# A change to a kernel

A Trainium2 kernel in raw Bass. Each change is traced through the code before it is run; then its result is given, and at the end why.

## The inputs

From the reference program:

~~~python
kernel_name = 'mk_xattn_ffn_d1_seqx_r4_3b9cda'
~~~

The reference program's inputs, by name, type and shape:

~~~text
x: float32 [8, 256, 512]
ctx_2048: float32 [8, 256, 512]
mask_Bx1x2048_fk1: float32 [8, 1, 512]
L0_xattn_Wq: float32 [256, 256]
L0_xattn_bq: float32 [256]
L0_xattn_Wk: float32 [256, 256]
L0_xattn_bk: float32 [256]
L0_xattn_Wv: float32 [256, 256]
L0_xattn_bv: float32 [256]
L0_ffn_router_w: float32 [8, 512]
L0_ffn_shared_gate: float32 [352, 512]
L0_ffn_shared_up: float32 [352, 512]
L0_ffn_shared_down: float32 [512, 352]
L0_ffn_w_gate: float32 [8, 352, 512]
L0_ffn_w_up: float32 [8, 352, 512]
L0_ffn_w_down: float32 [8, 512, 352]
~~~

## The kernel

This version passes the check below. Parts that the changes do not touch are left out, as marked.

~~~python
import concourse.bass as bass
from concourse import mybir
from contextlib import ExitStack
F32 = mybir.dt.float32
BF = mybir.dt.bfloat16
HF = mybir.dt.float16
U32 = mybir.dt.uint32
I32 = mybir.dt.int32
ALU = mybir.AluOpType
ACT = mybir.ActivationFunctionType
AX = mybir.AxisListType
B = 8
T = 512
NU = 16
NG = 32
NE = 8
NTILE = 39
NP = 20
NPRE = 3
NX = 53
QP = (0, 1, 0)
KP = (0, 0, 1)
NK = 55
IT = 1 / 8
IW = (128, 128, 96)
class Queue:
    def __init__(self):
        self.items = []
    def at(self, when, emit):
        self.items.append((when, len(self.items), emit))
    def run(self, eng):
        for _, _, emit in sorted(self.items, key=lambda x: x[:2]):
            emit(eng)
class Chain:
    def __init__(self, sem):
        self.sem, self.n = sem, 0
    def step(self, eng, ins):
        ins.then_inc(self.sem, 1)
# ... lines 39 to 45 stand in the diff
    recs = nc.dram_tensor("scr_recs", (NU, 128, 32), F32, kind="Internal").ap()
    xs = nc.dram_tensor("scr_xs", (256 * NP, T), BF, kind="Internal").ap()
    ys = nc.dram_tensor("scr_ys", (128 * NTILE, T), BF, kind="Internal").ap()
    stack = ExitStack()
    with stack:
        def sb(name, shape, dt):
            return stack.enter_context(nc.sbuf_tensor(name, shape, dt))
        def sem(name):
            return stack.enter_context(nc.semaphore(name))
        X = sb("X", [128, 16, T], F32)
        ident = sb("ident", [128, 128], F32)
        identb = sb("identb", [128, 128], BF)
        SW = sb("SW", [128, 4384], F32)
        sgw = SW[:, 0:1440].rearrange("p (k i) -> p k i", k=4)
        suw = SW[:, 1440:2848].rearrange("p (k i) -> p k i", k=4)
        sdw = SW[:, 2848:4384].rearrange("p (k i) -> p k i", k=3)
        YB0 = sb("YB0", [128, 8, T], BF)
        BIG = sb("BIG", [128, 8, 4352], BF)
        big = BIG[:, :, :].rearrange("p e n -> p (e n)")
        QK = big[:, 0:12288].bitcast(HF).rearrange("p (a b c d) -> p a b c d", a=3, b=2, c=4)
        identh = big[:, 12288:12416].bitcast(HF)
        SQ = big[:, 13312:15360].bitcast(F32).rearrange("p (a t) -> p a t", a=2)
        SQW = big[:, 15360:17408].bitcast(F32).rearrange("p (i k c) -> p i k c", i=2, k=2)
        OO = big[:, 17408:17664].bitcast(F32)
        late = big[:, 24576:34816].bitcast(F32)
        VT = late[:, 0:4096].rearrange("p (a b c d) -> p a b c d", a=2, b=4, c=16)
        FB = late[:, 4096:5120].rearrange("p (a t) -> p a t", a=2)
        E = sb("E", [128, 4, 4, T], F32)
        CT = sb("CT", [128, 2, 2, T], F32)
        XN = sb("XN", [128, 2, 2, T], F32)
        WP = sb("WP", [128, 3072], F32)
        WQ = WP[:, 0:1536].rearrange("p (a b c) -> p a b c", a=3, b=2)
        PT = WP[:, 1536:2560].bitcast(HF).rearrange("p (a b c) -> p a b c", a=2, b=2)
        ML = sb("ML", [128, 2, 4, T], F32)
        MB, U, A = ML[:, 0, 0:2, :], ML[:, 0, 2:4, :], ML[:, 1, 0:2, :]
        RB, T1 = ML[:, 1, 2, :], ML[:, 1, 3, :]
        bvB = sb("bvB", [128, 256], F32)
        bqkc = sb("bqkc", [128, 4], F32)
        smc = sb("smc", [128, 32], F32)
        TM = sb("TM", [128, B, 32], F32)
# ... lines 86 to 92 left out
        NMP = sb("NMP", [128, 2, 4, 8], HF)
        NT = sb("NT", [8, 2, T], HF)
# ... lines 95 to 109 left out
        PS = stack.enter_context(nc.psum_tensor("PS", [128, 8, T], F32))
# ... lines 111 to 114 left out
        ZP = ef[:, 1664:1760].bitcast(HF).rearrange("p (r k t) -> p r k t", r=2, k=3)
# ... lines 116 to 120 left out
        HS = WP[:, 0:2048].rearrange("p (r a n) -> p r a n", r=2, a=2)
        HS2 = ML[:, 1, :, :]
        H2 = (3, 0, 1, 2)
        at = [2944]
        def table(shape, dt=F32, rows=128):
            n = 1
            for k in shape:
                n *= k
            v = late[0:rows, at[0]:at[0] + n]
            at[0] += n
            if dt is not F32:
                v = v.bitcast(dt)
            return v if len(shape) == 1 else v.rearrange("p (a b) -> p a b", a=shape[0])
        LG = table([T], rows=8)
        LT, LE = table([4, 8]), table([4, 8])
        LM, LS = table([4]), table([4])
        EQ = table([4, 8])
        OH = [table([16, 8]), table([16, 8])]
        MM, PF, TT, S0, S1, PO = (table([16, 8]) for _ in range(6))
        CM = late[:, at[0] - 512:at[0] - 512 + 8 * NTILE].rearrange("p (a b) -> p a b", b=8)
        NI = table([8], I32)
        TC, I0, I1, BX = (table([8]) for _ in range(4))
        SF = table([16])
        EF = table([NTILE])
        tri, ones = table([128]), table([128])
        rv = rev8[:, :].rearrange("p (o a) -> p o a", o=1).broadcast_to([128, 4, 8])
        cf = CT[:, :, :, :].rearrange("p a b n -> p (a b n)").bitcast(BF)
        xf = XN[:, :, :, :].rearrange("p a b n -> p (a b n)").bitcast(BF)
        XS = [cf[:, 1024 * i:1024 * i + 1024].rearrange("p (a n) -> p a n", a=2) for i in range(2)]
        XT = [cf[:, 2048 + 1024 * i:3072 + 1024 * i].rearrange("p (k n) -> p k n", k=4) for i in range(2)]
        YS = [xf[:, 1024 * i:1024 * i + 1024].rearrange("p (a n) -> p a n", a=2) for i in range(2)]
        HT = [xf[:, 2048 + 768 * i:2816 + 768 * i].rearrange("p (k n) -> p k n", k=3) for i in range(2)]
        HE = E[:, 2, 0, 0:384].bitcast(BF).rearrange("p (a n) -> p a n", a=2)
        GB = E[:, 0, 0:4, :].rearrange("p a t -> p (a t)").bitcast(BF).rearrange("p (a t) -> p a t", a=8)
        def qb(u):
            return (u % 3 - 1) % 3
        s = {n: sem(n) for n in (
# ... lines 158 to 164 stand in the diff
        s_ct = [sem(f"ct{i}") for i in range(2)]
        s_mb = [sem(f"mb{i}") for i in range(2)]
        s_pw = [sem(f"pw{i}") for i in range(2)]
        s_ld = [sem(f"ld{i}") for i in range(3)]
# ... lines 169 to 175 stand in the diff
        pe, act, dve, pool, sp = (Queue() for _ in range(5))
        dch, pch = Chain(s["dch"]), Chain(s["pch"])
        ring, mring = [], []
        for g in range(NG):
            for st in range(4):
                for jj in range(2):
                    ring.append((g / 2 + (st + .5 * jj) * IT, ("x", g, st, jj)))
                    for a in range(2):
                        mring.append((g / 2 - 1 + (st + .1 + .5 * jj + .01 * a) * IT, ("s", g, st, jj, a)))
            ring.append((g / 2 - 1 + 5.75 * IT, ("n", g)))
        for w in range(NU):
            ring += [(w - 3 + 3.75 * IT, ("q", w, 0)), (w - 3 + 4.75 * IT, ("q", w, 1)),
                     (w - 3 + 6.75 * IT, ("k", w, 0)), (w - 3 + 7.75 * IT, ("k", w, 1))]
            mring += [(w - 2 + .75 * IT, ("v", w, 0)), (w - 2 + 2.75 * IT, ("v", w, 1))]
        mring.append((-3 + 3.6 * IT, ("w",)))
        for b in range(B):
            mring.append((2 * b - 3 + 3.7 * IT if b == 0 else 2 * b - 4 + 5.8 * IT, ("f", b)))
        ring.sort()
        mring.sort()
        zi = {name: i for i, (_, name) in enumerate(ring)}
        yi = {name: i for i, (_, name) in enumerate(mring)}
        when_at = {name: t for t, name in ring + mring}
        NRING, NMX = len(ring), len(mring)
        def slot(name):
            return 3 + 2 * (zi[name] % 2)
        def take_slot(e, name):
            if zi[name] >= 2:
                e.wait_ge(s["rc"], zi[name] - 1)
        def take_bank(e, name):
            if yi[name] >= 3:
                e.wait_ge(s["mc"], yi[name] - 2)
        def load_x(b):
            return lambda e: e.dma_start(X[:, 2 * b:2 * b + 2, :], x[b].rearrange("(o p) t -> p o t", p=128))\
                .then_inc(s_x[b], 16)
        def load_source(e, b):
            e.dma_start(CT[:, b % 2, :, :], ctx[b].rearrange("(o p) t -> p o t", p=128)).then_inc(s_ct[b % 2], 16)
        def load_mask(e, b):
            e.dma_start(MB[:, b % 2, :], mask[b:b + 1, :].broadcast_to([128, T])).then_inc(s_mb[b % 2], 16)
# ... lines 214 to 217 left out
        def sp_setup(e):
# ... lines 219 to 226 left out
            e.dma_start(bvB[:, :], bv.broadcast_to([128, 256])).then_inc(s["cst"], 16)
# ... lines 228 to 230 left out
            def f(e):
                if i == 0:
                    e.wait_ge(s["fz"], 1)
                e.dma_start(xs[256 * i:256 * i + 256].rearrange("(a p) t -> p a t", p=128), YB0[:, 0:2, :])\
                    .then_inc(s["fill"], 16)
            return f
        for i in range(NP):
            sp.at(3.27 + .5 * i, fill_slots(i))
        def load_tm(e):
            m8 = mask.rearrange("b (c t) -> b c t", t=32)
            for b in range(B):
                e.dma_start(TM[:, b, :], m8[b:b + 1].broadcast_to([8, 16, 32])).then_inc(s["tm"], 16)
        sp.at(0.3, load_tm)
        for b in range(2, B):
            sp.at(2 * b - 6 + .02, load_x(b))
# ... lines 246 to 249 left out
        sp.at(10.02, load_shared)
        sp.at(-20, sp_setup)
# ... lines 252 to 255 left out
        def pool_setup(e):
# ... lines 257 to 259 left out
            e.memset(OO, 1.0).then_inc(s["oo"], 1)
            e.memset(zero[:, :], 0.0)
            e.memset(identh, 0.0).then_inc(s["id"], 1)
            e.wait_ge(s["id"], 1)
            e.affine_select(out=identh, in_=identh, compare_op=ALU.not_equal, fill=1.0, base=0,
                            pattern=[[-1, 128]], channel_multiplier=1).then_inc(s["id"], 1)
            e.memset(ident[:, :], 0.0).then_inc(s["id"], 1)
            e.wait_ge(s["id"], 3)
            e.affine_select(out=ident[:, :], in_=ident[:, :], compare_op=ALU.not_equal, fill=1.0, base=0,
                            pattern=[[-1, 128]], channel_multiplier=1).then_inc(s["id"], 1)
            e.memset(identb[:, :], 0.0).then_inc(s["id"], 1)
            e.wait_ge(s["id"], 5)
            e.affine_select(out=identb[:, :], in_=identb[:, :], compare_op=ALU.not_equal, fill=1.0, base=0,
                            pattern=[[-1, 128]], channel_multiplier=1).then_inc(s["id"], 1)
            e.iota(iotai[:, :], [[1, NTILE]], base=0, channel_multiplier=0).then_inc(s["id"], 1)
            e.wait_ge(s["id"], 7)
            e.tensor_copy(iotaf[:, :], iotai[:, :]).then_inc(s["id"], 1)
            e.wait_ge(s["id"], 8)
            e.tensor_scalar(rev8[:, :], iotaf[:, 0:8], -1.0, 8.0, ALU.mult, ALU.add).then_inc(s["id"], 1)
            e.memset(VT[:, :, :, :, 16:32], 1.0).then_inc(s["vt1"], 1)
            e.memset(YB0[:, 0:2, :], 0.0).then_inc(s["fz"], 1)
        pool.at(-20, pool_setup)
        def aux_store(e):
            e.wait_ge(s["ax"], 1)
            def q_row(r, p, k):
                e.dma_start(auxq[:, r, :].rearrange("b (c t) -> b c t", t=32), ZP[:, p, k, :]).then_inc(s["axw"], 16)
            def k_row(r, p):
                e.dma_start(auxk[:, r, :].rearrange("b (c t) -> b c t", t=32), ZP[:, p, 2, :]).then_inc(s["axw"], 16)
            q_row(0, 0, 0)
            q_row(1, 1, 0)
            q_row(2, 0, 1)
            q_row(3, 1, 1)
            q_row(4, 0, 1)
            k_row(2, 0)
            k_row(3, 0)
            k_row(4, 1)
            e.dma_start(auxk[:, 0:2, :].rearrange("b r t -> b (r t)"), ef[0:8, 0:512].bitcast(HF))\
                .then_inc(s["axw"], 16)
# ... lines 298 to 316 stand in the diff
            e.wait_ge(s["msk"], 16)
            e.tensor_scalar(Z[:, 0, :], MK[:, :], -1.0, 32000.0, ALU.add, ALU.mult)
            e.tensor_scalar(Z[:, 1, :], MK[:, :], 32000.0, None, ALU.mult)
            dch.step(e, e.tensor_scalar(Z[:, 2, :], MK[:, :], -1.0, 32000.0, ALU.add, ALU.mult))
            dch.step(e, e.tensor_copy(ZP[:, 0, :, :], Z[:, :, :]))
            e.tensor_tensor(ZP[:, 1, :, :], Z[:, :, :], ZP[:, 0, :, :], ALU.subtract).then_inc(s["ax"], 1)
        dve.at(-10.8, dve_aux)
        def norm(n, tA, tP, tB, tN):
            k = 2 if n < 8 else 4
            x0 = 2 * n if n < 8 else 4 * (n - 8)
            def stage_a(e):
                if n < 8:
                    e.wait_ge(s_x[n], 16)
                else:
                    e.wait_ge(s["a"], 4 * (n - 7))
                if n:
                    e.wait_ge(s["lnB"], n)
                for i in range(k):
                    dch.step(e, e.bn_stats(ST6[:, i, :], X[:, x0 + i, :]))
                for i in range(k):
                    ins = e.bn_aggr(MV[:, i, :], ST6[:, i, :])
                dch.step(e, ins)
                e.tensor_scalar(VE[:, 0:k], MV[:, 0:k, 1], 1e-5, None, ALU.add).then_inc(s["lnA"], 1)
            def stage_p(e):
                e.wait_ge(s["lnA"], n + 1)
                if n:
                    e.wait_ge(s["lnB"], n)
                e.tensor_tensor(R0[:, 0:k], VE[:, 0:k], mhalf[:, 0:k], ALU.pow).then_inc(s["lnP"], 1)
            def stage_b(e):
                e.wait_ge(s["lnP"], n + 1)
                if n >= 2:
                    e.wait_ge(s["xn"], n - 1)
                r, t, rr = R0[:, 0:k], RT[:, 0:k], RR[:, n % 2, 0:k]
                dch.step(e, e.tensor_tensor(t, r, r, ALU.mult))
                dch.step(e, e.tensor_tensor(t, t, VE[:, 0:k], ALU.mult))
                dch.step(e, e.tensor_scalar(t, t, -0.5, 1.5, ALU.mult, ALU.add))
                dch.step(e, e.tensor_tensor(rr, r, t, ALU.mult))
                e.scalar_tensor_tensor(NMR[:, n % 2, 0:k], MV[:, 0:k, 0], -1.0, rr, ALU.mult, ALU.mult)\
                    .then_inc(s["lnB"], 1)
            def normalise(e):
                e.wait_ge(s["lnB"], n + 1)
                if n < 8:
                    if n >= 2:
                        e.wait_ge(s["rp"], zi["q", 2 * n - 3, 1] + 1)
                    dst = XN[:, n % 2, :, :]
                else:
# ... lines 363 to 366 left out
                    elif n == 8:
                        e.wait_ge(s["mp"], yi["v", 15, 1] + 1)
                        e.wait_ge(s["rp"], zi["k", 15, 1] + 1)
                    else:
                        e.wait_ge(s["rp"], zi["q", 15, 1] + 1)
# ... lines 372 to 381 left out
        def weight_norms():
            name = ("w",)
            bank = yi[name] % 3
            def squares(e):
# ... lines 386 to 388 left out
                e.activation(SQW[:, 1, :, :], WQ[:, 1, :, :], ACT.Square).then_inc(s["sw2"], 1)
            act.at(-15, squares)
            def mm(e):
                e.wait_ge(s["sw2"], 1)
                e.wait_ge(s["oo"], 1)
# ... lines 394 to 398 left out
                ins.then_inc(s["mp"], 1)
            pe.at(when_at[name], mm)
            def fetch(e):
                e.wait_ge(s["mp"], yi[name] + 1)
                dch.step(e, e.tensor_copy(NQK, PS[:, bank, 0:4]))
                e.tensor_tensor(BB, bqkc[:, :], bqkc[:, :], ALU.mult)
                e.tensor_scalar(NQK[:, 0:2], NQK[:, 0:2], 131072.0, None, ALU.mult).then_inc(s["mc"], 1)
            dve.at(when_at[name] + DA, fetch)
            def base_q(e):
                e.wait_ge(s["mc"], yi[name] + 1)
                pch.step(e, e.tensor_scalar(BB, BB, 512.0, None, ALU.mult))
                pch.step(e, e.tensor_tensor(IQ, NQK[:, 0:2], BB[:, 0:2], ALU.add))
# ... lines 411 to 414 left out
        def balance(b):
# ... lines 416 to 418 left out
            def squares(e):
                e.wait_ge(s_ct[b % 2], 16 * (b // 2 + 1))
                if b >= 2:
                    e.wait_ge(s["mp"], yi["f", b - 2] + 1)
# ... lines 423 to 425 left out
                ins.then_inc(s["sqa"], 1)
            act.at(-14 if b == 0 else when_at[name] - 1.2 * IT, squares)
            def mm(e):
                take_bank(e, name)
                e.wait_ge(s["sqa"], b + 1)
                for kt in range(2):
                    ins = e.matmul(PS[:, bank, 0:1], OO, SQA[:, b % 2, kt:kt + 1], start=(kt == 0), stop=(kt == 1))
                ins.then_inc(s["mp"], 1)
            pe.at(when_at[name], mm)
            def fetch(e):
                e.wait_ge(s["mp"], yi[name] + 1)
                if b:
                    e.wait_ge(s["krd"], b)
                e.tensor_tensor(KN, NQK[:, 2:4], PS[:, bank, 0:1].broadcast_to([128, 2]), ALU.mult)\
                    .then_inc(s["mc"], 1)
            dve.at(when_at[name] + DA, fetch)
            def ratio(e):
                e.wait_ge(s["mc"], yi[name] + 1)
                if b >= 2:
                    e.wait_ge(s["rc"], zi["k", 2 * b - 3, 1] + 1)
                pch.step(e, e.tensor_tensor(KN, KN, BB[:, 2:4], ALU.add))
                pch.step(e, e.tensor_scalar(KN, KN, 1e-30, None, ALU.max))
                pch.step(e, e.tensor_tensor(KN, KN, PW[:, 2:4], ALU.pow))
                e.tensor_tensor(r8, KN, IQ, ALU.mult).then_inc(s["krd"], 1)
            pool.at(when_at[name] + .31 * IT, ratio)
            def invert(e):
                e.wait_ge(s["krd"], b + 1)
                e.reciprocal(sk, r8).then_inc(s["krr"], 1)
            dve.at(when_at[name] + .6 * IT, invert)
            def columns(e):
                e.wait_ge(s["krr"], b + 1)
                e.tensor_tensor(bq, bqkc[:, 0:2], r8, ALU.mult)
                pch.step(e, e.tensor_scalar(sk, sk, 256.0, None, ALU.mult))
                e.tensor_tensor(bk, bqkc[:, 2:4], sk, ALU.mult).then_inc(s["bal"], 1)
            pool.at(when_at[name] + .32 * IT, columns)
        def project_qk(w, i):
            b, o = w // 2, w % 2
            def half(h):
                name = ("qk"[i], w, h)
                cols = slice(256 * h, 256 * h + 256)
                def mm(e):
# ... lines 467 to 474 left out
                    for kt in range(2):
                        src = XN[:, b % 2, kt, cols] if i == 0 else CT[:, b % 2, kt, cols]
                        ins = e.matmul(PS[:, slot(name), 0:256], WQ[:, i, kt, 128 * o:128 * o + 128], src,
                                       start=(kt == 0), stop=(kt == 1))
                    ins.then_inc(s["rp"], 1)
                pe.at(when_at[name], mm)
                def evac(e):
                    e.wait_ge(s["rp"], zi[name] + 1)
                    e.wait_ge(s["bal"], b + 1)
                    if w and h == 0:
                        e.wait_ge(s["fr%d" % i], w)
                    e.activation(FB[:, i, cols], PS[:, slot(name), 0:256], ACT.Identity,
                                 bias=COL[:, b % 2, 4 * i + 2 + o:4 * i + 3 + o],
                                 scale=COL[:, b % 2, 4 * i + o:4 * i + o + 1]).then_inc(s["rc"], 1)
                act.at(when_at[name] + DA, evac)
            half(0)
            half(1)
        def split_part(w, i):
            b = w // 2
            name = ("qk"[i], w, 1)
            chain = pch if w or i else dch
            t1 = T1[:, :] if w or i else ef[:, 7168:7680]
            fr, pt = s["fr%d" % i], s["pt%d" % i]
            z = zero[:, 0:1].broadcast_to([128, T])
            def split(e):
                e.wait_ge(s["rc"], zi[name] + 1)
                e.wait_ge(s_mb[b % 2], 16 * (b // 2 + 1))
                if w == 0:
                    e.wait_ge(s["id"], 1)
                if w:
                    e.wait_ge(pt, w)
                    e.wait_ge(s_pw[i], 48 * w)
                    e.wait_ge(s["pt%d" % (1 - i)], w + i)
                e.tensor_tensor(t1, FB[:, i, :], MB[:, b % 2, :], ALU.mult).then_inc(fr, 1)
                e.wait_ge(fr, w + 1)
                chain.step(e, e.tensor_tensor(PT[:, i, 0, :], t1, z, ALU.add))
                e.tensor_tensor(PT[:, i, 1, :], t1, PT[:, i, 0, :], ALU.subtract).then_inc(pt, 1)
            (pool if w or i else dve).at(when_at[name] + .4 * IT, split)
            def write(e):
                e.wait_ge(pt, w + 1)
                for m in range(3):
                    e.dma_start(prt[w, i, :, 16 * m:16 * m + 16, :], PT[:, i, (QP, KP)[i][m], :]).then_inc(s_pw[i], 16)
            sp.at(when_at[name] + 1.7 * IT, write)
        def load_unit(w):
            b = w // 2
            def emit(e):
                e.wait_ge(s_pw[0], 48 * (w + 1))
# ... lines 522 to 533 stand in the diff
            def part(j):
                name = ("v", w, j)
                st = 2 * half + j
                bank = yi[name] % 3
                def mm(e):
                    take_bank(e, name)
                    if j == 0:
                        e.wait_ge(s_ct[b % 2], 16 * (b // 2 + 1))
                        if w == 0:
                            e.wait_ge(s["w2"], 16)
                    for kt in range(2):
                        ins = e.matmul(PS[:, bank, 0:256], CT[:, b % 2, kt, 128 * st:128 * st + 128],
                                       WQ[:, 2, kt, :], start=(kt == 0), stop=(kt == 1))
                    ins.then_inc(s["mp"], 1)
                pe.at(when_at[name], mm)
                def evac(e):
                    e.wait_ge(s["mp"], yi[name] + 1)
                    if w == 0 and j == 0:
                        e.wait_ge(s["cst"], 32)
                    if b >= 2:
                        e.wait_ge(s["av"], 16 * (b - 1))
                    e.tensor_tensor(VT[:, b % 2, st, :, 0:16], PS[:, bank, 0:256].rearrange("p (h d) -> p h d", d=16),
                                    bvB[:, :].rearrange("p (h d) -> p h d", d=16), ALU.add).then_inc(s["mc"], 1)
                dve.at(when_at[name] + DA, evac)
                def scale(e):
                    e.wait_ge(s["mc"], yi[name] + 1)
                    v = VT[:, b % 2, st, :, 0:16]
                    m = smc[:, 4 * b + st:4 * b + st + 1].rearrange("p (a c) -> p a c", a=1).broadcast_to([128, 16, 16])
                    e.tensor_tensor(v, v, m, ALU.mult).then_inc(s["vs"], 1)
                pool.at(when_at[name] + .4 * IT, scale)
            part(0)
            part(1)
        def load_ctx(b):
            def emit(e):
                e.wait_ge(s["mp"], yi["v", 2 * b - 3, 1] + 1)
                e.wait_ge(s["rp"], zi["k", 2 * b - 3, 1] + 1)
                load_source(e, b)
                e.wait_ge(s["pt0"], 2 * b - 2)
                e.wait_ge(s["pt1"], 2 * b - 2)
                load_mask(e, b)
            sp.at(when_at["v", 2 * b - 3, 1] + .4 * IT, emit)
        def scores_max(g):
            u, j0 = g // 2, 2 * (g % 2)
            for tt in range(4):
                for jj in range(2):
                    for a in range(2):
                        name = ("s", g, tt, jj, a)
# ... lines 581 to 587 stand in the diff
                        def mx(e, tt=tt, jj=jj, a=a, name=name):
                            e.wait_ge(s["mp"], yi[name] + 1)
                            c = 4 * tt + 2 * a + jj
                            e.tensor_reduce(MX[:, g % 2, c:c + 1], PS[:, yi[name] % 3, :], AX.X, ALU.max)\
                                .then_inc(s["mc"], 1)
                        pe.at(when_at[name], mm)
                        dve.at(when_at[name] + DA, mx)
            last = ("s", g, 3, 1, 1)
            def split(e):
                e.wait_ge(s["mc"], yi[last] + 1)
                if g >= 2:
                    e.wait_ge(s["rp"], zi["n", g - 2] + 1)
                top = MX[:, g % 2, :].rearrange("p (t a j) -> p t a j", t=4, a=2)
                p = NMP[:, g % 2, :, :].rearrange("p t (a q j) -> p t a q j", a=2, q=2)
                dch.step(e, e.tensor_scalar(p[:, :, :, 0, :], top, -1 / 32768, None, ALU.mult))
                e.scalar_tensor_tensor(p[:, :, :, 1, :], top, -1 / 32768, p[:, :, :, 0, :], ALU.mult, ALU.subtract)\
                    .then_inc(s["nm"], 1)
            dve.at(when_at[last] + DA + .001 * IT, split)
            name = ("n", g)
            turned = PS[0:8, slot(name), :].bitcast(HF)
            def turn(e):
                take_slot(e, name)
                e.wait_ge(s["nm"], g + 1)
                if g == 0:
                    e.wait_ge(s["id"], 2)
                for tt in range(4):
                    ins = e.transpose(turned[:, 128 * tt:128 * tt + 128], NMP[:, g % 2, tt, :], identh)
                ins.then_inc(s["rp"], 1)
            pe.at(when_at[name], turn)
            def evac(e):
                e.wait_ge(s["rp"], zi[name] + 1)
                if g >= 2:
                    e.wait_ge(s_nl[g % 2], 32 * (g // 2))
                e.activation(NT[:, g % 2, :], turned[:, 0:T], ACT.Copy).then_inc(s["rc"], 1)
# ... lines 622 to 628 stand in the diff
            sp.at(when_at[name] + .3 * IT, place)
        def attend(g):
            u, j0, b = g // 2, 2 * (g % 2), g // 4
            t0 = g / 2
            for st in range(4):
                for jj in range(2):
                    name = ("x", g, st, jj)
                    def mm(e, st=st, jj=jj, name=name):
                        if st == 0 and jj == 0:
                            e.wait_ge(s_nl[g % 2], 32 * (g // 2 + 1))
                        take_slot(e, name)
                        for a in range(2):
                            rows = slice(64 * a, 64 * a + NK)
                            ins = e.matmul(PS[:, slot(name) + a, :],
                                           QK[rows, qb(u), 1, j0 + jj, 128 * st:128 * st + 128],
                                           QK[rows, qb(u), 0, j0 + jj, :], start=True, stop=True)
                        ins.then_inc(s["rp"], 1)
                    pe.at(when_at[name], mm)
                    def ex(e, st=st, jj=jj, name=name):
                        e.wait_ge(s["rp"], zi[name] + 1)
                        if 4 * g + st >= 4:
                            e.wait_ge(s["av"], 4 * g + st - 3)
                        elif st == 0 and jj == 0:
                            e.wait_ge(s["axw"], 10 * 16)
                            e.wait_ge(s["pt0"], 1)
                        e.activation(E[:, st, 2 * jj:2 * jj + 2, :], PS[:, slot(name):slot(name) + 2, :], ACT.Exp,
                                     scale=1 / 1024).then_inc(s["rc"], 1)
                    act.at(when_at[name] + DA, ex)
                def av(e, st=st):
                    e.wait_ge(s["rc"], zi["x", g, st, 1] + 1)
                    if st == 0:
                        if g:
                            e.wait_ge(s["ave"], g)
                        else:
                            e.wait_ge(s["vt1"], 1)
                        if g % 4 == 0:
                            e.wait_ge(s["vs"], 4 * (b + 1))
# ... lines 666 to 669 left out
                    ins.then_inc(s["av"], 1)
                pe.at(t0 + (st + 1.25) * IT, av)
            def evac(e):
                e.wait_ge(s["av"], 4 * g + 4)
                if g >= 2:
                    e.wait_ge(s_u[g % 2], 16 * (g // 2))
                e.activation(U[:, g % 2, :], PS[:, AVB, :], ACT.Copy).then_inc(s["ave"], 1)
            act.at(t0 + 4.6 * IT, evac)
            def move(e):
                e.wait_ge(s["ave"], g + 1)
                e.dma_start(usc[u, g % 2], U[:, g % 2, :]).then_inc(s_u[g % 2], 16)
            sp.at(t0 + 5.2 * IT, move)
        def finish_unit(u):
            b, o = u // 2, u % 2
            t0 = u + 1 + 6 / 32
            def read(e):
                e.wait_ge(s_u[0], 16 * (u + 1))
                e.wait_ge(s_u[1], 16 * (u + 1))
                if u:
                    e.wait_ge(s["rr"], u)
                src = usc[u].rearrange("g (h d) t -> (g h) d t", d=32)
                e.dma_start(SM[:, :], src[:, 16, :].rearrange("h (c t) -> h c t", t=32)).then_inc(s["sr"], 16)
                if u == 0:
                    e.wait_ge(s["ax"], 1)
                if u >= 2:
                    e.wait_ge(s["a"], u - 1)
                e.dma_start(A[:, u % 2, :], src[:, 0:16, :]).then_inc(s_ua[u % 2], 16)
            sp.at(t0 + 5 / 32, read)
            def recip(e):
                e.wait_ge(s["sr"], 16 * (u + 1))
                if u:
                    e.wait_ge(s["rw"], 16 * u)
                if u == 0:
                    e.wait_ge(s["tm"], 16 * B)
                dch.step(e, e.reciprocal(RC[:, :], SM[:, :]))
                e.tensor_tensor(RC[:, :], RC[:, :], TM[:, b, :], ALU.mult).then_inc(s["rr"], 1)
            dve.at(t0 + 14.9 / 32, recip)
# ... lines 707 to 725 stand in the diff
        norm(0, -12, -13, -11, -11)
        norm(1, -1.5, -1.45, -1.4, -1.35)
        for b in range(2, B):
            norm(b, 2 * b - 5 + .70, 2 * b - 5 + .75, 2 * b - 4 + .31, 2 * b - 4 + .40)
        for w in range(NU):
            project_qk(w, 0)
            project_qk(w, 1)
            split_part(w, 0)
            split_part(w, 1)
            project_v(w)
            load_unit(w)
        for b in range(2, B):
            load_ctx(b)
        for g in range(NG):
            scores_max(g)
            attend(g)
        for u in range(NU):
            finish_unit(u)
        seq = [("T", 0, 0), ("T", 0, 1), ("T", 1, 0), ("G", 0, 2), ("T", 1, 1), ("G", 0, 0), ("T", 2, 0), ("R", 0),
               ("G", 1, 2), ("T", 2, 1), ("T", 3, 0), ("R", 1), ("T", 3, 1), ("G", 2, 2), ("R", 2), ("G", 3, 2), ("R", 3),
               ("G", 0, 1), ("C",), ("G", 1, 0), ("G", 1, 1)]
        seq += [("D", 0, nt) for nt in range(NPRE)] + [("G", 2, 0), ("G", 2, 1), ("G", 3, 0), ("G", 3, 1)]
        last = [("D", blk, nt) for blk in range(4) for nt in range(4)][NPRE:]
        guq = [q for q in seq if q[0] in "TG"]
        gi = {q: i for i, q in enumerate(guq)}
        tq = {q: i for i, q in enumerate([q for q in guq if q[0] == "T"])}
        hq = {q: i for i, q in enumerate([q for q in guq if q[0] == "G"])}
        dq = {q: i for i, q in enumerate([q for q in seq + last if q[0] in "RDC"])}
        ndq = len(dq) - len(last)
        tuse = {blk: gi["T", blk, 1] for blk in range(4)}
        base, dt_ = 17.0, 1 / 32
        tb = base + len(seq) * dt_ + 1
        def when(item):
            if item in last:
                return tb + NP + 2.1 + last.index(item) * 2.5
            if item in (("R", 3), ("C",)):
                return base + (seq.index(item) + 1.2) * dt_
            return base + seq.index(item) * dt_
        def wait_pair(e, q):
            i = gi[q] - 2
            if i >= 0:
                p = guq[i]
                if p[0] == "T":
# ... lines 769 to 771 left out
        def bc(ap, n=4):
            return ap.rearrange("p (a o) -> p a o", o=1).broadcast_to([128, n, 8])
        def turn_block(blk, j):
            item = ("T", blk, j)
            pair = 2 * (gi[item] % 2)
            def mm(e):
                if blk == 0 and j == 0:
                    e.wait_ge(s["mc"], NMX)
                    e.wait_ge(s["rc"], NRING)
# ... lines 781 to 795 left out
        def shared_gate_up(blk, it):
# ... lines 797 to 800 left out
                def f(e):
                    if c == 0 and k == 0:
                        wait_pair(e, item)
                        e.wait_ge(s["te"], 2 * (blk + 1))
                        if blk == 0:
                            e.wait_ge(s["sw"], 48)
                    wide = w + 8 if it == 2 and c == 0 else w
                    ins = e.matmul(PS[0:wide, pair + c, :], (sgw, suw)[c][:, k, 128 * it:128 * it + wide],
                                   yT[blk][:, k, :], start=(k == 0), stop=(k == 3))
                    if c == 1 and k == 3:
                        ins.then_inc(s["gu"], 1)
# ... lines 812 to 815 left out
            def tanh(e):
# ... lines 817 to 825 left out
                else:
                    e.wait_ge(s_pw[0], 48 * NU)
                    e.wait_ge(s_pw[1], 48 * NU)
                e.activation(TH[0:w, hq[item] % 2, :], PS[0:w, pair, :], ACT.Tanh, scale=0.5).then_inc(s["th"], 1)
            act.at(when(item) + .5 * dt_, tanh)
            def hidden(e):
                e.wait_ge(s["th"], hq[item] + 1)
                if it == 2:
                    e.wait_ge(s["lg"], blk + 1)
                    if blk == 0:
                        e.wait_ge(s["pt0"], NU)
                        e.wait_ge(s["pt1"], NU)
                    else:
                        e.wait_ge(s["a"], NU - 1 if blk == 1 else NU)
                    dst = HS2[0:w, H2[blk], :]
                else:
# ... lines 842 to 844 left out
                    else:
                        e.wait_ge(s["rp"], NRING)
                        e.wait_ge(s["mp"], NMX)
                        e.wait_ge(s_pw[0], 48 * NU)
                        dst = HS[0:w, blk, it, :]
                e.scalar_tensor_tensor(dst, TH[0:w, hq[item] % 2, :], 1.0, PS[0:w, pair + 1, :],
                                       ALU.add, ALU.mult).then_inc(s["h"], 1)
            dve.at(when(item) + .7 * dt_, hidden)
        def router(blk):
# ... lines 854 to 866 left out
            def top2(e):
# ... lines 868 to 875 left out
                dch.step(e, e.tensor_reduce(LS, LE, AX.X, ALU.add))
                dch.step(e, e.reciprocal(LS, LS))
                dch.step(e, e.tensor_tensor(LE, LE, bc(LS), ALU.mult))
                for c in range(2):
# ... lines 880 to 885 left out
                    if c == 0:
                        dch.step(e, e.scalar_tensor_tensor(LE, OH[0][:, t, :], -2.0, LE, ALU.mult, ALU.add))
            tr = when(("T", 2, 1)) + .7 * dt_ if blk == 0 else when(item) + .1 * dt_
# ... lines 889 to 893 left out
        def route():
# ... lines 895 to 897 left out
            def total(e):
                e.tensor_tensor(MM, OH[0], OH[1], ALU.add).then_inc(s["M"], 1)
# ... lines 900 to 909 left out
            def slots(e):
# ... lines 911 to 916 left out
                def running(src, a, b, n):
                    d = 1
                    while d < n:
                        dst = a if src is not a else b
                        e.tensor_copy(dst[:, 0:d], src[:, 0:d])
                        st(e, e.tensor_tensor(dst[:, d:n], src[:, d:n], src[:, 0:n - d], ALU.add))
                        src = dst
                        d *= 2
                    return src
                s_ = running(TT, S0, S1, 16)
                e.tensor_scalar(NI, s_[:, 15, :], 127.0, None, ALU.add)
# ... lines 928 to 933 left out
                st(e, e.tensor_tensor(PO, PO, PF, ALU.add))
                st(e, e.tensor_tensor(PO, PO, BX.rearrange("p (o a) -> p o a", o=1).broadcast_to([128, 16, 8]),
                                      ALU.add))
                for i in range(2):
                    st(e, e.tensor_tensor(OH[i], OH[i], PO, ALU.mult))
                    st(e, e.tensor_reduce(SF, OH[i], AX.X, ALU.add))
                    st(e, e.tensor_copy(SL[:, i, :], SF))
                st(e, e.tensor_tensor(CM, bc(iotaf[:, :], NTILE),
                                      inc.rearrange("p (o a) -> p o a", o=1).broadcast_to([128, NTILE, 8]),
                                      ALU.is_ge))
                st(e, e.tensor_reduce(EF, CM, AX.X, ALU.add))
# ... lines 945 to 963 left out
        def shared_down(blk, nt):
# ... lines 965 to 984 left out
            def evac(e):
# ... lines 986 to 988 left out
                e.scalar_tensor_tensor(acc, PS[:, bank, :], 0.5, acc, ALU.mult, ALU.add).then_inc(s["de"], 1)
            dve.at(when(item) + .7 * dt_, evac)
        def add_base(blk):
            def f(e):
                e.wait_ge(s["xn"], 8 + blk + 1)
                for nt in range(4):
                    ins = e.tensor_tensor(X[:, 4 * blk + nt, :], X[:, 4 * blk + nt, :], Y[blk % 2][:, nt, :], ALU.add)
                ins.then_inc(s["ba"], 1)
            return f
        def narrow(blk):
            def f(e):
                e.wait_ge(s["xn"], 8 + blk + 1)
                if blk == 0:
                    e.wait_ge(s["fill"], 16 * NP)
                if blk == 2:
                    e.wait_ge(s["pt0"], NU)
                    e.wait_ge(s["pt1"], NU)
                if blk == 3:
                    e.wait_ge(s["ave"], NG)
                    e.wait_ge(s_u[0], 16 * NU)
                    e.wait_ge(s_u[1], 16 * NU)
                e.activation(YBF[blk], Y[blk % 2], ACT.Copy).then_inc(s["yb"], 1)
            return f
        for q in seq + last:
            if q[0] == "T":
# ... lines 1014 to 1024 left out
        norm(10, 14.80, 14.85, 15.10, when(("T", 0, 1)) + .6 * dt_)
        t0 = when(("G", 0, 0))
        norm(11, t0 + .8 * dt_, t0 + .85 * dt_, t0 + .9 * dt_, when(("G", 1, 2)) + .56 * dt_)
        act.at(when(("T", 0, 1)) + .55 * dt_, narrow(0))
        act.at(when(("T", 1, 1)) + .55 * dt_, narrow(1))
# ... lines 1030 to 1033 left out
        pool.at(t0 + .9 * dt_, add_base(2))
        pool.at(t0 + .95 * dt_, add_base(3))
        def early_expert(i):
            def f(e):
                if i <= 2:
                    e.wait_ge(s["rp"], zi["x", 31 if i else 29, 3, 1] + 1)
                if i == 3:
                    e.wait_ge(s["rc"], zi["k", 15, 1] + 1)
                if i >= 5:
                    e.wait_ge(s["av"], 4 * NG)
                load_expert(i)(e)
            return f
        for i in range(7):
            pool.at(15.3 if i == 0 else 16.95 + i / 1000 if i < 4 else t0 + (.86 + i / 1000) * dt_, early_expert(i))
        expert, regs = {}, []
        def load_slots(j):
            def f(e):
                if j == 0:
                    e.wait_ge(s["sc"], 16 * 32)
                    e.wait_ge(s["ba"], 3)
                    e.wait_ge(s["yb"], 3)
                    e.wait_ge(s["gu"], tuse[2] + 1)
                if j >= 2:
                    e.wait_ge(s["xt"], j - 1)
                e.dma_start(XS[j % 2], xs[256 * j:256 * j + 256].rearrange("(a p) t -> p a t", p=128))\
                    .then_inc(s_xs[j % 2], 16)
            sp.at(tb + j - 1.5, f)
# ... lines 1061 to 1081 left out
        def gate_up(j, a):
# ... lines 1083 to 1113 left out
            def hidden(e):
# ... lines 1115 to 1120 left out
                e.scalar_tensor_tensor(HE[:, a, 0:352], TH[:, a, 0:352], 1.0, PS[:, 2 * a + 1, 0:352],
                                       ALU.add, ALU.mult).then_inc(s["h2"], 1)
# ... lines 1123 to 1148 left out
        def down(j, a):
# ... lines 1150 to 1170 left out
            if a == 1 or r == NTILE - 1:
# ... lines 1172 to 1175 left out
                sp.at(tb + j + 1.9, store)
# ... lines 1177 to 1184 left out
        def gather(i, c):
            n = 2 * i + c
            def f(e):
                if n == 0:
                    e.wait_ge(s_ys[0], 8 * NP)
                    e.wait_ge(s_ys[1], 8 * NP)
                    e.wait_ge(s["h"], len(hq))
                if n >= 8:
                    e.wait_ge(s["ga"], n - 7)
                e.indirect_dma_start(GB[:, n % 8, :], None, ys,
                                     bass.IndirectOffsetOnAxis(ap=SL[:, c, i:i + 1], axis=0)).then_inc(s_g[n % 8], 16)
            pool.at(te + n, f)
            def add(e):
# ... lines 1198 to 1202 left out
                e.scalar_tensor_tensor(X[:, i, :], GB[:, n % 8, :], M8[:, i, c:c + 1], X[:, i, :],
                                       ALU.mult, ALU.add).then_inc(s["ga"], 1)
            dve.at((when(("D", i // 4, i % 4)) + .5 if i >= NPRE else when(last[0]) + .1 + .1 * i) + .05 * c, add)
            if c:
# ... lines 1207 to 1209 left out
                sp.at(te + n + .7, store)
# ... lines 1211 to 1213 left out
        sp.at(1000, lambda e: e.wait_ge(s["out"], 16 * 16))
        block = stack.enter_context(nc.Block())
        @block.sync
        def _(eng):
            sp.run(eng)
# ... lines 1219 to 1230 left out
def kernel(**inputs):
# ... lines 1232 to 1238 left out
    def rows(w):
        return c(w.T.reshape(-1, 128, w.shape[0]).transpose(1, 0, 2))
    def down(w):
        t = np.zeros((384, w.shape[0]), w.dtype)
        t[:352] = w.T
        return t.reshape(3, 128, w.shape[0]).transpose(1, 0, 2).reshape(128, -1)
    mask = a["mask_Bx1x2048_fk1"].reshape(8, 512)
    arrays = {
# ... lines 1247 to 1249 left out
        "maskc": c(mask.reshape(32, 128).T),
        "wqkv": c(np.stack([rows(a[p + n]) for n in ("Wq", "Wk", "Wv")], axis=1)),
        "bqk": c(np.concatenate([a[p + "bq"].reshape(2, 128).T, a[p + "bk"].reshape(2, 128).T], axis=1)),
# ... lines 1253 to 1260 left out
    args = {n: nc.dram_tensor(f"in_{n}", v.shape, mybir.dt.from_np(v.dtype), kind="ExternalInput").ap()
            for n, v in arrays.items()}
    out = nc.dram_tensor("out_0", (8, 256, 512), F32, kind="ExternalOutput").ap()
# ... lines 1264 to 1266 left out
~~~

## The check

Each version is built for the chip and then run in the instruction-level simulator with its race detector on. The run must end, and the outputs must be finite and agree with the reference within bounds. A version can fail by a data race, a semaphore race, a deadlock, NaN or inf, wrong values, a read of memory that it has not written, or a refusal by the build. The simulator fills memory that was never written with NaN and refuses most reads of bytes that still belong to an earlier tile. The race detector takes semaphore waits and drains, with what follows from them, as order. Queue order serves between TensorE's matmuls and transposes, except in the row-tile case below; on another engine it does not order a compute instruction's write after an earlier compute instruction's read, whatever the distance. It also counts as data races, when nothing orders them, two engines on one PSUM bank and 32-partition quadrant, reads included; two matmuls from different row tiles of one tiling mode into one bank and quadrant; and two Pool instructions in which different Q7 cores both read or both write the same 16 partitions, the cores being counted from each operand's start partition. A wait on an engine's compute instruction covers its earlier compute instructions. Most reads of SBUF or PSUM bytes last written under another tensor's name are refused, padding included.

## Change 1, to the kernel above

~~~diff
--- before.py
+++ after.py
@@ -39,7 +39,7 @@
         self.n += 1
         eng.wait_ge(self.sem, self.n)
 def xattn_moe(nc, x, ctx, mask, maskc, wqkv, bqk, bv, sg, su, sd, we, out):
-    prt = nc.dram_tensor("scr_parts", (NU, 2, 8, NK, T), HF, kind="Internal").ap()
+    prt = nc.dram_tensor("scr_parts", (NU, 2, 8, 48, T), HF, kind="Internal").ap()
     auxq = nc.dram_tensor("scr_auxq", (B, 5, T), HF, kind="Internal").ap()
     auxk = nc.dram_tensor("scr_auxk", (B, 7, T), HF, kind="Internal").ap()
     usc = nc.dram_tensor("scr_u", (NU, 2, 128, T), F32, kind="Internal").ap()
@@ -158,7 +158,7 @@
             "we", "fill", "fz", "tr", "M", "rt", "sc", "yb", "xt", "xte", "g2", "th2", "h2", "d2", "de2", "ga", "hp", "ht", "hte",
             "w1", "w2", "tm", "fr0", "fr1", "pt0", "pt1",
             "w", "sw", "msk", "ax", "axw", "id", "vt1", "cst", "nm", "av",
-            "rp", "rc", "mp", "mc", "oo", "sw2", "sqa", "bal0", "knd", "krd", "krr", "bal", "axp0",
+            "rp", "rc", "mp", "mc", "oo", "sw2", "sqa", "bal0", "knd", "krd", "krr", "bal",
             "ave", "vs", "sr", "rr", "rw", "rb", "a", "lnA", "lnP", "lnB", "xn",
             "dch", "pch", "gu", "te", "th", "h", "lg", "dn", "de", "ba", "y", "le", "rx", "out")}
         s_x = [sem(f"x{i}") for i in range(B)]
@@ -169,7 +169,6 @@
         s_nl = [sem(f"nl{i}") for i in range(2)]
         s_u = [sem(f"u{i}") for i in range(2)]
         s_ua = [sem(f"ua{i}") for i in range(2)]
-        s_ap = [sem(f"axp{i}") for i in "eo"]
         s_ys = [sem(f"ys{i}") for i in range(2)]
         s_xs = [sem(f"xs{i}") for i in range(2)]
         s_g = [sem(f"gth{i}") for i in range(8)]
@@ -298,19 +297,6 @@
             e.dma_start(auxk[:, 5:7, :].rearrange("b r t -> b (r t)"), ef[0:8, 512:1024].bitcast(HF))\
                 .then_inc(s["axw"], 16)
         pool.at(-12.5, aux_store)
-        def aux_place(b):
-            def f(e):
-                if b < 2:
-                    e.wait_ge(s["axw"], 10 * 16)
-                for i in range(2):
-                    n = 7 if i else 5
-                    src = (auxq, auxk)[i][b].rearrange("(o r) t -> o r t", o=1).broadcast_to([8, n, T])
-                    for o in range(2):
-                        e.dma_start(prt[2 * b + o, i, :, 48:48 + n, :], src).then_inc(s_ap[b % 2] if b else s["axp0"], 16)
-            return f
-        pool.at(-12.4, aux_place(0))
-        for b in range(1, B):
-            sp.at(-1 + .1 if b == 1 else 2 * b - 4 + .1, aux_place(b))
         def dve_aux(e):
             e.memset(ef[0:8, 0:512].bitcast(HF), 32000.0)
             e.memset(ef[0:8, 512:1024].bitcast(HF), 32768.0)
@@ -522,12 +508,17 @@
                 e.wait_ge(s_pw[1], 48 * (w + 1))
                 if w >= 3:
                     e.wait_ge(s["rp"], zi["x", 2 * w - 5, 3, 1] + 1)
-                e.wait_ge(s_ap[b % 2], 64 * ((b + 1) // 2)) if b else e.wait_ge(s["axp0"], 64)
+                if w == 0:
+                    e.wait_ge(s["axw"], 10 * 16)
+                done = s_ld[w % 3]
                 for i in range(2):
-                    src = prt[w, i].rearrange("(j a) r t -> a r j t", a=2)
-                    n = NK if i else NX
+                    src = prt[w, i].rearrange("(j a) m t -> a m j t", a=2)
+                    aux = (auxq, auxk)[i][b].rearrange("r (o t) -> r o t", o=1)
+                    n = 7 if i else 5
                     for a in range(2):
-                        e.dma_start(QK[64 * a:64 * a + n, qb(w), i, :, :], src[a, 0:n]).then_inc(s_ld[w % 3], 16)
+                        e.dma_start(QK[64 * a:64 * a + 48, qb(w), i, :, :], src[a]).then_inc(done, 16)
+                        e.dma_start(QK[64 * a + 48:64 * a + 48 + n, qb(w), i, :, :], aux.broadcast_to([n, 4, T]))\
+                            .then_inc(done, 16)
             sp.at(w - 2 + 2.9 * IT, emit)
         def project_v(w):
             b, half = w // 2, w % 2
@@ -581,7 +572,7 @@
                         def mm(e, tt=tt, jj=jj, a=a, name=name):
                             take_bank(e, name)
                             if g % 2 == 0 and tt == jj == a == 0:
-                                e.wait_ge(s_ld[u % 3], 4 * 16 * (u // 3 + 1))
+                                e.wait_ge(s_ld[u % 3], 8 * 16 * (u // 3 + 1))
                             rows = slice(64 * a, 64 * a + NX)
                             e.matmul(PS[:, yi[name] % 3, :], QK[rows, qb(u), 0, j0 + jj, 128 * tt:128 * tt + 128],
                                      QK[rows, qb(u), 1, j0 + jj, :], start=True, stop=True).then_inc(s["mp"], 1)
@@ -622,7 +613,7 @@
             act.at(when_at[name] + DA, evac)
             def place(e):
                 e.wait_ge(s["rc"], zi[name] + 1)
-                e.wait_ge(s_ld[u % 3], 4 * 16 * (u // 3 + 1))
+                e.wait_ge(s_ld[u % 3], 8 * 16 * (u // 3 + 1))
                 for a in range(2):
                     e.dma_start(QK[64 * a + NX:64 * a + NK, qb(u), 0, j0:j0 + 2, :], NT[4 * a:4 * a + 4, g % 2, :])\
                         .then_inc(s_nl[g % 2], 16)
@@ -707,19 +698,21 @@
             def spread(e):
                 e.wait_ge(s["rr"], u + 1)
                 e.dma_start(recs[u], RC[:, :]).then_inc(s["rw"], 16)
+            sp.at(t0 + 17.5 / 32, spread)
+            def gather_back(e):
                 e.wait_ge(s["rw"], 16 * (u + 1))
                 if u:
                     e.wait_ge(s["a"], u)
                 e.dma_start(RB[:, :], recs[u].rearrange("(h o c) t -> h o (c t)", o=1, c=16)
                             .broadcast_to([8, 16, T])).then_inc(s["rb"], 16)
-            sp.at(t0 + 17.5 / 32, spread)
+            sp.at(t0 + 26 / 32, gather_back)
             def add(e):
                 e.wait_ge(s["rb"], 16 * (u + 1))
                 e.wait_ge(s_ua[u % 2], 16 * (u // 2 + 1))
                 e.wait_ge(s["xn"], b + 1)
                 pch.step(e, e.tensor_tensor(RB[:, :], A[:, u % 2, :], RB[:, :], ALU.mult))
                 e.tensor_tensor(X[:, u, :], X[:, u, :], RB[:, :], ALU.add).then_inc(s["a"], 1)
-            pool.at(t0 + 24 / 32, add)
+            pool.at(t0 + 33 / 32, add)
         weight_norms()
         for b in range(B):
             balance(b)
~~~

### Trace

**Step 1. The hunks in order.**
- `prt` loses its aux rows. Its shape goes from (NU,2,8,55,T) to (NU,2,8,48,T).
- The semaphore `axp0` is dropped from the name list.
- The pair `s_ap` is dropped.
- `aux_place` is removed with its Pool emission at -12.4 and its SP emissions for b = 1..7.
- `load_unit` waits on `axw` for w = 0. It issues 8 DMAs per unit into `QK` where there were 4, the aux rows coming straight from `auxq`/`auxk`.
- The `s_ld` wait in `scores_max` becomes 8*16*(u//3+1).
- The same wait in `place` becomes 8*16*(u//3+1).
- `spread` in `finish_unit` is split. The reload of `RB` becomes `gather_back` on SP at t0+26/32, and Pool's `add` moves from t0+24/32 to t0+33/32.

**Step 2. The size of `prt`.** The writer uses `prt[w, i, :, 16 * m:16 * m + 16, :]` for m = 0, 1, 2, so rows 0..47 are all written and nothing lies past the end. The reader takes `src[a]`, which is [48,4,512], into `QK[64a:64a+48, qb(w), i, :, :]`, also [48,4,512]. `s_pw` at 48*(w+1) covers all three writes of both halves.

**Step 3. Aux rows: does each row get the content it had?** Before, rows 48..52 of Q came from `auxq[b]` and rows 48..54 of K from `auxk[b]`, repeated over heads. Now n = 5 for i = 0 and 7 for i = 1. The view is [n,1,T] broadcast to [n,4,T], and the destinations are partitions 48..52 or 48..54, and 112..116 or 112..118. The bytes are the same, and the targets are disjoint from the 48-row loads. A repeated source is allowed by the Trainium skill's DMA page; only a repeated destination is a hazard.

**Step 4. Order of the aux reads.** `aux_store` posts five q rows, three k rows and two row pairs: 10 increments of 16, so 160. `load_unit(0)` on SP waits `e.wait_ge(s["axw"], 10 * 16)`. Later units are issued from the same SP queue after that wait, so their reads are ordered too. `aux_store` needs only `ax`, from DVE at -10.8, which needs `msk`. SP reaches `load_unit(0)` at -2+2.9/8 = -1.64, after its setup. No cycle arises here.

**Step 5. `s_ld` counts.** Unit 0 gives 8*16 = 128 on `s_ld[0]`, unit 3 brings it to 256, and unit 15 to 768. The waits ask 128 at u = 0, 256 at u = 3 and 768 at u = 15. Unit 3's loads wait for `zi["x", 1, 3, 1] + 1`, a matmul of unit 0 that runs after its scores wait, so no foreign increment can meet an earlier wait. The same wait closes reuse of the `QK` slot.

**Step 6. Removed semaphores.** The printed users of `s_ap` and `axp0` were `aux_place` and one line of `load_unit`, and both are gone. Pool no longer stops at `axw`. The first writer of `E` in `ex` has its own wait on 160, so that order does not rest on the removed one.

**Step 7. `gather_back` in the steady state.** With t0 = u+1+6/32, `spread(u)` stands at u+1+23.5/32 on SP, `gather_back(u)` at u+2, and `add(u)` on Pool at u+2+7/32. For u = 0: `gather_back` at 2.0, `add` at 2.219, then `read(1)` at 2.344 with no wait on `a`. For u = 7: `gather_back(7)` at 9.0 waits `a` >= 7, given by `add(6)` at Pool 8.219, which needs `gather_back(6)` at SP 8.0. `read(8)` at 10-21/32 = 9.344 also waits `a` >= 7. `RB` is overwritten only after the previous add. This part holds.

**Step 8. The last unit against the tail.** For u = 15, t0 = 16.1875. `gather_back` is at 17.0. `add(15)` was at 16.9375 and now stands at 16.1875+33/32 = 17.21875 on Pool. The tail begins at `base` = 17.0, so does any Pool instruction now ahead of `add(15)` need its result?

In `seq`, `("G", 0, 0)` has index 5, so the later `t0 = when(("G", 0, 0))` is 17+5/32 = 17.15625. Pool then has:
- `pool.at(t0 + .9 * dt_, add_base(2))` at 17.1844.
- `pool.at(t0 + .95 * dt_, add_base(3))` at 17.1859.

Both are ahead of 17.21875 in the sorted Pool queue; before the change both came after 16.9375.

`add_base(3)` begins with `e.wait_ge(s["xn"], 8 + blk + 1)`, so `xn` >= 12. There are twelve norms, 0..11, so the twelfth increment is that of norm 11. Its `normalise` waits `lnB` >= 12, which follows its `stage_b`, `stage_p` and `stage_a`. For n = 11, `stage_a` has `e.wait_ge(s["a"], 4 * (n - 7))`, so `a` >= 16.

The only printed increment of `a` is one per `add(u)`, and 16 needs `add(15)`. Pool sits at `add_base(3)` waiting for `xn` = 12, DVE sits at norm 11 waiting for `a` = 16, and the instruction that would give it stands behind `add_base(3)` on Pool. That is a closed cycle.

**Step 9. A second link of the same cycle.** `stage_p` of norm 11 has tP = t0+.85/32 = 17.1828 and waits `lnA` >= 12. The lines that place it on a queue are left out. If it runs on Pool, the stop comes there already; the cycle through `add_base(3)` does not depend on it.

**Step 10. Can anything break the cycle?** Each engine takes its queue in the sorted order of `Queue.run`, and a semaphore wait holds that engine's stream. Norm 10 needs `a` >= 12, given by `add(11)` at 13.219, before 14.85, so only norm 11 is caught. No schedule lets `add(15)` pass.

**Step 11. Weighing.** The aux and `s_ld` changes hold, and no race was found in them. The moved Pool `add` makes a circular wait at the tail that is certain on every schedule. The run is expected to stop there with Pool and DVE blocked.

Verdict before the run: it deadlocks (chance of passing: 3 in 100).

### Result

The version deadlocked.

~~~text
DeadlockException: Deadlock detected!
simulate(): machine quiescent with 5 timeline(s) still parked — deadlock:
  Core 0: PL waits for DVE, DVE waits for PL.
  Core 0: PL is stuck at I-12484 (EventSemaphore, just before kernel.py:330): lnA (Sem155) is 11 and must be >= 12. DVE I-11187 (TensorScalarPtr, kernel.py:325) would add 1, but comes 9 instructions after I-11173, where DVE is stuck.
  Core 0: DVE is stuck at I-11173 (EventSemaphore, just before kernel.py:321): a (Sem154) is 15 and must be >= 16. PL I-12506 (TensorTensor, kernel.py:714) would add 1, but comes 15 instructions after I-12484, where PL is stuck.
  Core 0: SP is stuck at I-808 (EventSemaphore, just before kernel.py:1051): sc (Sem106) is 0 and must be >= 512. PL I-12512 (DMACopy, kernel.py:946) would add 16, but comes 19 instructions after I-12484, where PL is stuck; 31 more instructions would add to it.
  Core 0: PE is stuck at I-4112 (EventSemaphore, just before kernel.py:779): h (Sem164) is 2 and must be >= 3. DVE I-11202 (TensorScalarPtr, kernel.py:843) would add 1, but comes 17 instructions after I-11173, where DVE is stuck; 9 more instructions would add to it.
  Core 0: ACT is stuck at I-9150 (EventSemaphore, just before kernel.py:360): lnB (Sem157) is 11 and must be >= 12. DVE I-11198 (TensorScalarPtr, kernel.py:340) would add 1, but comes 15 instructions after I-11173, where DVE is stuck.
~~~

## Trying a fix

Step 8, with step 9's likely Pool `stage_p` confirmed: PL waits for `lnA` 12, DVE for `a` 16, and the `add(15)` that would give it is 15 instructions behind on Pool. A repair must place only the last `add` ahead of norm 11's `stage_p` at 17.1828.

~~~diff
--- before.py
+++ after.py
@@ -713,5 +713,5 @@
                 pch.step(e, e.tensor_tensor(RB[:, :], A[:, u % 2, :], RB[:, :], ALU.mult))
                 e.tensor_tensor(X[:, u, :], X[:, u, :], RB[:, :], ALU.add).then_inc(s["a"], 1)
-            pool.at(t0 + 33 / 32, add)
+            pool.at(t0 + (24 if u == NU - 1 else 33) / 32, add)
         weight_norms()
         for b in range(B):
~~~

`add(15)` returns to 16.9375 on Pool, before `stage_p`, and raises `a` to 16. It waits for `gather_back(15)` at 17.0 on SP, where no printed entry between `spread(15)` and it needs later Pool work; `load_slots(0)` comes at 17.375. Semaphores order `RB` and `A` whatever the placement. The risk is a left-out SP entry in that gap, or a race in the tail that the deadlock hid. Chance of passing: 86 in 100.

The patched version passed the check.

The run confirms that placing `add(15)` at 16.9375, with its `RB` reload left at 17.0, lets the check finish; the patched version was not run on a chip. The patch cures the cycle and gives up the later `add` for the last unit alone. "must place only the last `add`" is too strong: norm 11's `stage_p` and `add_base(3)`, with what follows from them, could by the printed times instead be moved past 17.21875; that was not run.

## Why change 1 failed

The rule comes from `Queue.run` and the waits: an engine never passes a wait whose missing increment depends, directly or through another engine's wait, on an instruction later in its own sorted queue, and here that holds on every run. Before the change, the place of `add(15)` ahead of all of norm 11 protected these lines. A chip would hang too (not run): the Trainium skill's page on debugging hangs names an unsatisfiable set of semaphore waits as a cause.

The trace in hindsight. Step 8 decided it, by placing `add(15)` behind tail work on Pool that depends on its increment. One claim there is false: "Pool sits at `add_base(3)`". The message has Pool at the `lnA` wait of norm 11's `stage_p`, at 17.1828, before `add_base(2)` at 17.1844 and `add_base(3)` at 17.1859. Step 9 named that earlier stop but left it open, since the placing line is left out; the result settles it. Step 6 rests on the left-out declaration of `ef`, and step 10's "only norm 11 is caught" on the left-out calls of norms 8 and 9. The pass of the patched version bears out the aux and `s_ld` steps as far as the simulator goes.

To carry over. When a change moves a step later in an engine's time-sorted queue, work out its new time for the last trip as well, and compare it with the instructions that it now stands behind on that engine, the next phase's included: none may wait, directly or through another engine, for the step's own increment.
